# A change to a kernel

A Trainium2 kernel in raw Bass. Each change is traced through the code before it is run; then its result is given, and at the end why.

## The inputs

From the reference program:

~~~python
kernel_name = 'mk_prb_d1_jaxref_r8_2dfa84'
_drawn_inputs = setup_inputs
def setup_inputs(seed: int=0):
    np.random.seed(seed)
    _w = jnp.asarray
    def _L0_attn_setup():
        import jax, jax.numpy as jnp
        import numpy as np
        D_INNER, DT_RANK, D_STATE = (256, 64, 16)
        B_SZ, L = (2, 128)
        key = jax.random.key(seed)
        ks = jax.random.split(key, 4)
        x = jax.random.normal(ks[0], (B_SZ, L, D_INNER), dtype=jnp.float32)
        W_xproj = jax.random.normal(ks[1], (DT_RANK + 2 * D_STATE, D_INNER), dtype=jnp.float32) * (1.0 / np.sqrt(D_INNER))
        W_dt = jax.random.normal(ks[2], (D_INNER, DT_RANK), dtype=jnp.float32) * (1.0 / np.sqrt(DT_RANK))
        b_dt = jax.random.normal(ks[3], (D_INNER,), dtype=jnp.float32) * 0.01
        A_log = jnp.log(jnp.broadcast_to(jnp.arange(1, D_STATE + 1, dtype=jnp.float32), (D_INNER, D_STATE)))
        D = jnp.ones((D_INNER,), dtype=jnp.float32)
        return {'x': x, 'W_xproj': W_xproj, 'W_dt': W_dt, 'b_dt': b_dt, 'A_log': A_log, 'D': D}
    _L0_attn_in = _L0_attn_setup()
    def _L0_ffn_setup():
        import jax, jax.numpy as jnp
        import numpy as np
        B, S, H = (2, 128, 256)
        E, K = (8, 2)
        F = 176
        FS = 704
        NORM_TOPK = False
        def _swiglu(x, wg, wu, wd):
            return jax.nn.silu(x @ wg) * (x @ wu) @ wd
        key = jax.random.key(seed)
        ks = jax.random.split(key, 9)
        s = 0.02
        return {'hidden_states': jax.random.normal(ks[0], (B, S, H), dtype=jnp.float32), 'Wr': jax.random.normal(ks[1], (H, E), dtype=jnp.float32) * s, 'Wg': jax.random.normal(ks[2], (E, H, F), dtype=jnp.float32) * s, 'Wu': jax.random.normal(ks[3], (E, H, F), dtype=jnp.float32) * s, 'Wd': jax.random.normal(ks[4], (E, F, H), dtype=jnp.float32) * s, 'Sg': jax.random.normal(ks[5], (H, FS), dtype=jnp.float32) * s, 'Su': jax.random.normal(ks[6], (H, FS), dtype=jnp.float32) * s, 'Sd': jax.random.normal(ks[7], (FS, H), dtype=jnp.float32) * s, 'Wsg': jax.random.normal(ks[8], (H, 1), dtype=jnp.float32) * s}
    _L0_ffn_in = _L0_ffn_setup()
    _d = {'L0_attn_x': _L0_attn_in['x'], 'L0_attn_W_xproj': _L0_attn_in['W_xproj'], 'L0_attn_W_dt': _L0_attn_in['W_dt'], 'L0_attn_b_dt': _L0_attn_in['b_dt'], 'L0_attn_A_log': _L0_attn_in['A_log'], 'L0_attn_D': _L0_attn_in['D'], 'L0_ffn_Wr': _L0_ffn_in['Wr'], 'L0_ffn_Wg': _L0_ffn_in['Wg'], 'L0_ffn_Wu': _L0_ffn_in['Wu'], 'L0_ffn_Wd': _L0_ffn_in['Wd'], 'L0_ffn_Sg': _L0_ffn_in['Sg'], 'L0_ffn_Su': _L0_ffn_in['Su'], 'L0_ffn_Sd': _L0_ffn_in['Sd'], 'L0_ffn_Wsg': _L0_ffn_in['Wsg']}
    _x0 = _d['L0_attn_x']
    _d['L0_attn_x'] = jax.random.normal(jax.random.fold_in(jax.random.key(seed), 1), (2, 512, 256), dtype=_x0.dtype)
    del _x0
    return _d
def setup_inputs(seed=0):
    import zlib
    import numpy as np
    out = dict(_drawn_inputs(seed))
    spreads = {'L0_attn_D': (1.0, 0.6)}
    factors = {'L0_attn_b_dt': 36.513,
     'L0_ffn_Wr': 8.0,
     'L0_ffn_Wg': 8.0,
     'L0_ffn_Wu': 8.0,
     'L0_ffn_Wd': 8.0,
     'L0_ffn_Sg': 8.0,
     'L0_ffn_Su': 8.0,
     'L0_ffn_Sd': 8.0,
     'L0_ffn_Wsg': 8.0}
    for name, (base, spread) in spreads.items():
        noise = np.random.default_rng([zlib.crc32(name.encode()), seed]).standard_normal(out[name].shape)
        drawn = base * np.exp(spread * noise) if base else spread * noise
        out[name] = jnp.asarray(drawn.astype(out[name].dtype))
    for name, factor in factors.items():
        out[name] = (out[name] * factor).astype(out[name].dtype)
    return out
~~~

## The kernel

This version passes the check below.

~~~python
from contextlib import ExitStack
import concourse.bass as bass
from concourse import mybir
ALU = mybir.AluOpType
ACT = mybir.ActivationFunctionType
AX = mybir.AxisListType
F32 = mybir.dt.float32
F32R = mybir.dt.float32r
BF16 = mybir.dt.bfloat16
P = 128
NB = 2
L = 512
H = 256
KC = H // P
TB = L // P
NT = NB * TB
R = 64
N = 16
E = 8
FE = 176
FS = 704
F = FS + E * FE
TAIL = F - N * P
TOPK = 2
EPS = 1e-5
SM_R, SM_G, SM_C, SM_B, SM, SMP = 0, E, E + 1, E + 1 + N, E + 1 + 2 * N, 64
PARTS, STP = 3, 32
ROW_B, ROWS = 1 + E, 1 + E + N
SK = PARTS * STP
WARM = 16
DA, HT, GB, UB, ACC = 0, 2, 4, 5, 6
def build(nc, x, wgu, wgu_tail, wd, wsm, wdel, wdt, bdt, alog, dskip, consts, selectors, out):
    ctx = ExitStack()
    with ctx:
        def sb(name, shape, dt=F32):
            return ctx.enter_context(nc.sbuf_tensor(name, shape, dt))
        def sem(name):
            return ctx.enter_context(nc.semaphore(name))
        def sems(name, n):
            return [sem(f"{name}{k}") for k in range(n)]
        ps = ctx.enter_context(nc.psum_tensor("ps", [P, 8, 512], F32))
        xt = sb("xt", [P, NT, H])
        xn = sb("xn", [P, NT, H])
        yacc = sb("yacc", [P, NT, H])
        xnT = sb("xnT", [P, KC, NB * L])
        xh = sb("xh", [P, KC, NB * L], F32R)
        xl = sb("xl", [P, KC, NB * L], F32R)
        delta = sb("delta", [P, KC, NB * L])
        u = sb("u", [P, KC, NB * L])
        soft = sb("soft", [P, KC, NB * L])
        dtr = sb("dtr", [R, NB, L])
        wsm_s = sb("wsm_s", [P, KC, SM])
        wdel_s = sb("wdel_s", [P, KC, R])
        wdt_s = sb("wdt_s", [R, KC, P])
        bdt_s = sb("bdt_s", [P, KC])
        dsk_s = sb("dsk_s", [P, KC])
        A = sb("A", [P, KC * N])
        dd = sb("dd", [P, KC, P])
        warm = sb("warm", [P, L], BF16)
        con = sb("con", [P, P + E * E])
        ident = con[:, 0:P]
        lower = con[:, P:P + E * E].rearrange("p (a b) -> p a b", a=E)
        sel = sb("sel", [SK, N * P + F], BF16)
        stats = sb("stats", [P, NT, 6])
        mv = sb("mv", [P, NT, 2])
        ve = sb("ve", [P, NT])
        sd = sb("sd", [P, NT])
        rs = sb("rs", [P, NT])
        rt = sb("rt", [P, NT])
        nm = sb("nm", [P, NT])
        sm = sb("sm", [P, NT, SM_B])
        rmx = sb("rmx", [P, NT])
        lg = sb("lg", [P, NT, E + 1])
        eg = sb("eg", [P, NT, E + 1])
        rsum = sb("rsum", [P, NT, 2])
        pr = sb("pr", [P, NT, E])
        beats = sb("beats", [P, TB, E, E])
        ties = sb("ties", [P, TB, E, E])
        rank = sb("rank", [P, TB, E])
        zt = sb("zt", [P, NT, PARTS, STP])
        zh = sb("zh", [P, TB, ROWS], BF16)
        stack = sb("stack", [SK, 1 + NB, L], BF16)
        bb = sb("bb", [P, 2, L])
        bx = sb("bx", [P, 2, KC, L])
        h = sb("h", [P, 2, KC, L])
        th = sb("th", [P, 2, L])
        us = sb("us", [P, 2, L])
        cb = sb("cb", [P, 2, L])
        ag = sb("ag", [P, 2, L])
        hid = sb("hid", [P, 2, L])
        wg_r = sb("wg_r", [P, 2, 2, KC, P])
        wg_h = sb("wg_h", [P, 2, 2, KC, P], F32R)
        wg_l = sb("wg_l", [P, 2, 2, KC, P], F32R)
        wd_r = sb("wd_r", [P, 2, H])
        x_in = sems("x_in", NB)
        con_in, wsm_in, wdel_in, wdt_in = map(sem, ("con_in", "wsm_in", "wdel_in", "wdt_in"))
        bdt_in, alog_in, dsk_in, sel_in = map(sem, ("bdt_in", "alog_in", "dsk_in", "sel_in"))
        wg_in = sems("wg_in", 2)
        wd_in = sems("wd_in", 2)
        stored = sem("stored")
        dve_chain = sem("dve_chain")
        act_chain = sem("act_chain")
        ve_ready = sem("ve_ready")
        sd_ready = sem("sd_ready")
        nm_ready = sem("nm_ready")
        xn_dve = sem("xn_dve")
        xn_act = sem("xn_act")
        xnT_ps = sem("xnT_ps")
        xnT_ready = sems("xnT_ready", KC)
        xh_ready = sem("xh_ready")
        xl_ready = sem("xl_ready")
        sm_ps = sem("sm_ps")
        dtr_ps = sem("dtr_ps")
        dtr_first = sem("dtr_first")
        dtr_ready = sem("dtr_ready")
        z_ps = sem("z_ps")
        z_abs = sem("z_abs")
        z_pos = sem("z_pos")
        soft_ready = sem("soft_ready")
        delta_ready = sem("delta_ready")
        u_pool = sem("u_pool")
        u_dve = sem("u_dve")
        dd_ready = sem("dd_ready")
        warm_ready = sem("warm_ready")
        zt_zero = sem("zt_zero")
        A_exp = sem("A_exp")
        A_ready = sem("A_ready")
        lg_ready = sem("lg_ready")
        eg_ready = sem("eg_ready")
        zt_ready = sem("zt_ready")
        zt_ps = sem("zt_ps")
        sm_copied = sem("sm_copied")
        stack_ready = sem("stack_ready")
        b_ps = sem("b_ps")
        b_copied = sem("b_copied")
        bx_ready = sem("bx_ready")
        c_ps = sem("c_ps")
        c_copied = sem("c_copied")
        dA_ready = sem("dA_ready")
        scanned = sem("scanned")
        hT_ready = sem("hT_ready")
        y_added = sem("y_added")
        wh_ready = sem("wh_ready")
        wl_first = sems("wl_first", 2)
        wl_ready = sem("wl_ready")
        g_ready = sem("g_ready")
        u_ready = sem("u_ready")
        tanh_ready = sem("tanh_ready")
        us_ready = sem("us_ready")
        ag_ready = sem("ag_ready")
        q_ready = sem("q_ready")
        hid_ready = sem("hid_ready")
        down_done = sem("down_done")
        y_final = sem("y_final")
        TURNED, FULL = (0, HT), (0, HT)
        LOW, SMALL = (GB, HT), (UB, HT + 1)
        TURNED_PARTS = (ACC + 1, UB, GB)
        STACK_B, STACK_C = (0, 2), (1, 2)
        hT = ps[:, HT:HT + 2, :].rearrange("p a (j d) -> p (a j) d", d=H)
        acc = ps[:, ACC:ACC + 2, :].rearrange("p a (j d) -> p (a j) d", d=H)
        def tiles(b):
            return slice(TB * b, TB * b + TB)
        def tokens(b):
            return slice(L * b, L * b + L)
        def state(b, n0, i):
            return N * b + n0 + 2 * i
        def chunk(b, n0, i):
            return (N + 1) * b + n0 + 2 * i
        def chunk_slot(b, n0):
            return ((N + 1) * b + n0) % 2
        def chunk_use(b, n0, i):
            return ((N + 1) * b + n0) // 2 + i + 1
        def after(b, n0):
            return (b, n0 + 1) if n0 < N else (b + 1, 0)
        def rows_of(n0):
            return P if n0 < N else TAIL
        def steps(eng, b, step, between=lambda b, n0: None):
            for n0 in range(2):
                step(b, n0, 0)
                between(b, n0)
            with eng.Fori(0, N // 2 - 2) as i:
                step(b, 2, i)
                step(b, 3, i)
            for n0 in range(N - 2, N + 1):
                step(b, n0, 0)
                between(b, n0)
        block = ctx.enter_context(nc.Block())
        @block.sync
        def _(sp):
            xv = x.rearrange("(t p) d -> p t d", p=P)
            ov = out.rearrange("(t p) d -> p t d", p=P)
            sp.dma_start(xt[:, tiles(0), :], xv[:, tiles(0), :]).then_inc(x_in[0], 16)
            sp.dma_start(con[:, :], consts).then_inc(con_in, 16)
            sp.dma_start(wdel_s[:, :, :], wdel).then_inc(wdel_in, 16)
            sp.dma_start(wsm_s[:, :, :], wsm).then_inc(wsm_in, 16)
            sp.dma_start(wdt_s[:, :, :], wdt).then_inc(wdt_in, 16)
            def load_gate_up(b, n0, i):
                m, slot = chunk(b, n0, i), chunk_slot(b, n0)
                if b == 0 and n0 in (2, 3):
                    sp.wait_ge(wl_first[slot], 1)
                elif not (b == 0 and n0 < 2):
                    sp.wait_ge(wl_ready, m - 3)
                if n0 == N:
                    sp.dma_start(wg_r[:, slot, :, :, 0:TAIL], wgu_tail).then_inc(wg_in[slot], 16)
                else:
                    src = wgu[bass.ds(n0 + 2 * i, 1)].rearrange("a p g k f -> (a p) g k f")
                    sp.dma_start(wg_r[:, slot, :, :, :], src).then_inc(wg_in[slot], 16)
            def load_down(b, n0, i):
                m, slot = chunk(b, n0, i), chunk_slot(b, n0)
                if not (b == 0 and n0 < 2):
                    sp.wait_ge(down_done, m - 1)
                if n0 == N:
                    sp.dma_start(wd_r[0:TAIL, slot, :], wd[N * P:F, :]).then_inc(wd_in[slot], 16)
                else:
                    sp.dma_start(wd_r[:, slot, :], wd[bass.ds((n0 + 2 * i) * P, P), :]).then_inc(wd_in[slot], 16)
            def store(b):
                for k in range(2):
                    t = slice(TB * b + 2 * k, TB * b + 2 * k + 2)
                    sp.wait_ge(y_final, 2 * b + k + 1)
                    sp.dma_start(ov[:, t, :], yacc[:, t, :]).then_inc(stored, 16)
            load_gate_up(0, 0, 0)
            sp.dma_start(xt[:, tiles(1), :], xv[:, tiles(1), :]).then_inc(x_in[1], 16)
            for b in range(NB):
                for n0 in range(4):
                    if (b, n0) != (0, 0):
                        load_gate_up(b, n0, 0)
                    if n0 > 0:
                        load_down(b, n0 - 1, 0)
                    elif b:
                        load_down(b - 1, N, 0)
                with sp.Fori(0, N // 2 - 2) as i:
                    for n0 in (4, 5):
                        load_gate_up(b, n0, i)
                        load_down(b, n0 - 1, i)
                load_gate_up(b, N, 0)
                load_down(b, N - 1, 0)
            load_down(NB - 1, N, 0)
            for b in range(NB):
                store(b)
            sp.wait_ge(stored, 16 * 2 * NB)
        @block.gpsimd
        def _(pool):
            def low_x(b):
                c = tokens(b)
                pool.wait_ge(xh_ready, b + 1)
                pool.tensor_tensor(xl[:, :, c], xnT[:, :, c], xh[:, :, c].bitcast(F32), ALU.subtract)\
                    .then_inc(xl_ready, 1)
            def low_w(n0):
                pool.wait_ge(wh_ready, n0 + 1)
                pool.tensor_tensor(wg_l[:, n0, :, :, :], wg_r[:, n0, :, :, :],
                                   wg_h[:, n0, :, :, :].bitcast(F32), ALU.subtract).then_inc(wl_first[n0], 1)
            def drift(b, kcs):
                c = tokens(b)
                pool.wait_ge(delta_ready, KC * b + kcs.stop)
                pool.tensor_tensor(u[:, kcs, c], delta[:, kcs, c], xnT[:, kcs, c], ALU.mult).then_inc(u_pool, 1)
            def drive(b, n0, i):
                s = state(b, n0, i)
                slot = n0 % 2
                pool.wait_ge(b_copied, s + 1)
                if not (b == 0 and n0 < 2):
                    pool.wait_ge(scanned, KC * (s - 1))
                if n0 == 0:
                    pool.wait_ge(u_pool, b + 1)
                    pool.wait_ge(u_dve, 1)
                bs = bb[:, slot, :]
                pool.tensor_tensor(bx[:, slot, :, :], u[:, :, tokens(b)],
                                   bs[:, None, :].to_broadcast([P, KC, L]), ALU.mult).then_inc(bx_ready, 1)
            def weigh(b, n0, i):
                m, slot, r = chunk(b, n0, i), chunk_slot(b, n0), rows_of(n0)
                pool.wait_ge(us_ready, m + 1)
                pool.wait_ge(c_copied, m + 1)
                pool.tensor_tensor(us[0:r, slot, :], us[0:r, slot, :], cb[0:r, slot, :], ALU.mult)\
                    .then_inc(q_ready, 1)
            def hidden(b, n0, i):
                m, slot, r = chunk(b, n0, i), chunk_slot(b, n0), rows_of(n0)
                pool.wait_ge(q_ready, m + 1)
                pool.wait_ge(ag_ready, m + 1)
                if not (b == 0 and n0 < 2):
                    pool.wait_ge(down_done, m - 1)
                pool.tensor_tensor(hid[0:r, slot, :], ag[0:r, slot, :], us[0:r, slot, :], ALU.mult)\
                    .then_inc(hid_ready, 1)
            def step(b, n0, i):
                nb, nn = after(b, n0)
                weighs_first = not (b == 0 and n0 == 0)
                if weighs_first:
                    weigh(b, n0, i)
                if nn < N and nb < NB:
                    drive(nb, nn, i)
                if not weighs_first:
                    weigh(b, n0, i)
                hidden(b, n0, i)
            def between(b, n0):
                if b + 1 < NB and n0 == 1:
                    low_x(b + 1)
                if b + 1 < NB and n0 == N - 2:
                    drift(b + 1, slice(0, KC))
            pool.memset(warm[:, :], 0.0).then_inc(warm_ready, 1)
            pool.memset(zt[:, :, :, :], 0.0).then_inc(zt_zero, 1)
            low_w(0)
            low_x(0)
            low_w(1)
            drift(0, slice(0, 1))
            drive(0, 0, 0)
            for b in range(NB):
                steps(pool, b, step, between)
        @block.scalar
        def _(act):
            act.dma_start(sel[:, :], selectors).then_inc(sel_in, 16)
            act.dma_start(A[:, :], alog).then_inc(alog_in, 16)
            act.dma_start(bdt_s[:, :], bdt).then_inc(bdt_in, 16)
            act.dma_start(dsk_s[:, :], dskip).then_inc(dsk_in, 16)
            def root(b):
                act.wait_ge(ve_ready, b + 1)
                act.activation(sd[:, tiles(b)], ve[:, tiles(b)], ACT.Sqrt).then_inc(sd_ready, 1)
            def normalise():
                act.wait_ge(nm_ready, 1)
                for t in range(2, 4):
                    act.activation(xn[:, t, :], xt[:, t, :], ACT.Identity, bias=nm[:, t:t + 1], scale=rs[:, t:t + 1])\
                       .then_inc(xn_act, 1)
            def turned_x(b):
                act.wait_ge(xnT_ps, b + 1)
                act.activation(xnT[:, 1, tokens(b)], ps[:, TURNED[b] + 1, :], ACT.Copy).then_inc(xnT_ready[1], 1)
            def low_rank(b):
                act.wait_ge(dtr_ps, b + 1)
                act.activation(dtr[:, b, :], ps[0:R, LOW[b], :], ACT.Copy).then_inc(dtr_ready, 1)
            def high_x(b):
                for kc in range(KC):
                    act.wait_ge(xnT_ready[kc], b + 1)
                act.activation(xh[:, :, tokens(b)], xnT[:, :, tokens(b)], ACT.Copy).then_inc(xh_ready, 1)
            def make_stack(k):
                act.wait_ge(zt_ps, k + 1)
                act.activation(stack[:, k, :], ps[0:SK, TURNED_PARTS[k], :], ACT.Copy).then_inc(stack_ready, 1)
            def high_w(b, n0, i):
                m, slot = chunk(b, n0, i), chunk_slot(b, n0)
                w = slice(0, rows_of(n0))
                act.wait_ge(wg_in[slot], 16 * chunk_use(b, n0, i))
                if not (b == 0 and n0 < 2):
                    act.wait_ge(g_ready, m - 1)
                act.activation(wg_h[:, slot, :, :, w], wg_r[:, slot, :, :, w], ACT.Copy).then_inc(wh_ready, 1)
            def soft_abs(b):
                for kc in range(KC):
                    act.wait_ge(z_ps, KC * b + kc + 1)
                    act.activation(soft[:, kc, tokens(b)], ps[:, FULL[b] + kc, :], ACT.Abs,
                                   bias=bdt_s[:, kc:kc + 1]).then_inc(z_abs, 1)
            def soft_exp(b):
                c = soft[:, :, tokens(b)]
                act.wait_ge(z_abs, KC * (b + 1))
                act.activation(c, c, ACT.Exp, scale=-1.0).then_inc(act_chain, 1)
            def soft_log(b):
                act.wait_ge(act_chain, b + 1)
                for kc in range(KC):
                    c = soft[:, kc, tokens(b)]
                    act.activation(c, c, ACT.Ln, bias=1.0).then_inc(soft_ready, 1)
            def router_exp(b):
                act.wait_ge(lg_ready, b + 1)
                act.activation(eg[:, tiles(b), :], lg[:, tiles(b), :], ACT.Exp).then_inc(eg_ready, 1)
            def b_copy(b, n0, i):
                s = state(b, n0, i)
                act.wait_ge(b_ps, s + 1)
                if not (b == 0 and n0 < 2):
                    act.wait_ge(bx_ready, s - 1)
                act.activation(bb[:, n0 % 2, :], ps[:, UB, :], ACT.Copy).then_inc(b_copied, 1)
            def decay(b, n0, i, kc):
                s = state(b, n0, i)
                if n0 == 0:
                    act.wait_ge(delta_ready, KC * b + kc + 1)
                if b == 0 and n0 == 0:
                    act.wait_ge(A_ready, 1)
                else:
                    act.wait_ge(scanned, KC * (s - 1) + kc + 1)
                n = n0 + 2 * i
                act.activation(ps[:, DA + kc, :], delta[:, kc, tokens(b)], ACT.Exp,
                               scale=A[:, bass.ds(kc * N + n, 1)]).then_inc(dA_ready, 1)
            def c_copy(b, n0, i):
                m, slot, r = chunk(b, n0, i), chunk_slot(b, n0), rows_of(n0)
                act.wait_ge(c_ps, m + 1)
                if not (b == 0 and n0 < 2):
                    act.wait_ge(q_ready, m - 1)
                act.activation(cb[0:r, slot, :], ps[0:r, UB, :], ACT.Copy).then_inc(c_copied, 1)
            def halve_up(b, n0, i):
                m, slot, r = chunk(b, n0, i), chunk_slot(b, n0), rows_of(n0)
                act.wait_ge(u_ready, m + 1)
                if not (b == 0 and n0 < 2):
                    act.wait_ge(hid_ready, m - 1)
                act.activation(us[0:r, slot, :], ps[0:r, UB, :], ACT.Copy, scale=0.5).then_inc(us_ready, 1)
            def tanh(b, n0, i):
                m, slot, r = chunk(b, n0, i), chunk_slot(b, n0), rows_of(n0)
                act.wait_ge(g_ready, m + 1)
                if not (b == 0 and n0 < 2):
                    act.wait_ge(ag_ready, m - 1)
                act.activation(th[0:r, slot, :], ps[0:r, GB, :], ACT.Tanh, scale=0.5).then_inc(tanh_ready, 1)
            def step(b, n0, i):
                nb, nn = after(b, n0)
                scans = nn < N and nb < NB
                if b == 0 and n0 == 0:
                    c_copy(b, n0, i)
                    for kc in range(KC):
                        decay(nb, nn, i, kc)
                    c_copy(nb, nn, i)
                    return
                if nb < NB:
                    high_w(nb, nn, i)
                halve_up(b, n0, i)
                if scans:
                    decay(nb, nn, i, 0)
                tanh(b, n0, i)
                if scans:
                    b_copy(nb, nn, i)
                    decay(nb, nn, i, 1)
                if nb < NB:
                    c_copy(nb, nn, i)
            def between(b, n0):
                if b + 1 < NB and n0 == 0:
                    high_x(b + 1)
                    soft_exp(b + 1)
                if b + 1 < NB and n0 == 1:
                    router_exp(b + 1)
                if b + 1 < NB and n0 == N - 2:
                    soft_log(b + 1)
                    make_stack(2)
            root(0)
            high_w(0, 0, 0)
            normalise()
            turned_x(0)
            high_x(0)
            high_w(0, 1, 0)
            root(1)
            act.wait_ge(alog_in, 16)
            act.activation(A[:, :], A[:, :], ACT.Exp).then_inc(A_exp, 1)
            act.wait_ge(bdt_in, 16)
            soft_abs(0)
            soft_exp(0)
            router_exp(0)
            soft_log(0)
            make_stack(0)
            halve_up(0, 0, 0)
            turned_x(1)
            b_copy(0, 0, 0)
            tanh(0, 0, 0)
            for kc in range(KC):
                decay(0, 0, 0, kc)
            low_rank(1)
            b_copy(0, 1, 0)
            make_stack(1)
            soft_abs(1)
            for b in range(NB):
                steps(act, b, step, between)
        @block.vector
        def _(dve):
            chain = [0]
            def link(ins):
                chain[0] += 1
                ins.then_inc(dve_chain, 1)
                dve.wait_ge(dve_chain, chain[0])
            def moments(b):
                t = tiles(b)
                dve.wait_ge(x_in[b], 16)
                for k in range(TB * b, TB * b + TB):
                    last = dve.bn_stats(stats[:, k, :], xt[:, k, :])
                link(last)
                for k in range(TB * b, TB * b + TB):
                    last = dve.bn_aggr(mv[:, k, :], stats[:, k, :])
                link(last)
                dve.tensor_scalar(ve[:, t], mv[:, t, 1], EPS, None, ALU.add).then_inc(ve_ready, 1)
            def roots(b):
                t = tiles(b)
                dve.wait_ge(sd_ready, b + 1)
                link(dve.reciprocal(rs[:, t], sd[:, t]))
                link(dve.tensor_tensor(rt[:, t], rs[:, t], rs[:, t], ALU.mult))
                link(dve.tensor_tensor(rt[:, t], rt[:, t], ve[:, t], ALU.mult))
                link(dve.tensor_scalar(rt[:, t], rt[:, t], -0.5, 1.5, ALU.mult, ALU.add))
                link(dve.tensor_tensor(rs[:, t], rs[:, t], rt[:, t], ALU.mult))
                dve.scalar_tensor_tensor(nm[:, t], mv[:, t, 0], -1.0, rs[:, t], ALU.mult, ALU.mult)\
                   .then_inc(nm_ready, 1)
            def normalise(b, count):
                for k in range(TB * b, TB * b + count):
                    dve.tensor_scalar(xn[:, k, :], xt[:, k, :], mv[:, k, 0:1], rs[:, k:k + 1],
                                      ALU.subtract, ALU.mult).then_inc(xn_dve, 1)
            def turned_x(b):
                dve.wait_ge(xnT_ps, b + 1)
                dve.tensor_copy(xnT[:, 0, tokens(b)], ps[:, TURNED[b], :]).then_inc(xnT_ready[0], 1)
            def parts(b, rows):
                t, w = tiles(b), rows.stop - rows.start
                link(dve.tensor_copy(zh[:, :, 0:w], zt[:, t, 0, rows]))
                link(dve.tensor_tensor(zt[:, t, 1, rows], zt[:, t, 0, rows], zh[:, :, 0:w], ALU.subtract))
                link(dve.tensor_copy(zh[:, :, 0:w], zt[:, t, 1, rows]))
                dve.tensor_tensor(zt[:, t, 2, rows], zt[:, t, 1, rows], zh[:, :, 0:w], ALU.subtract)\
                   .then_inc(zt_ready, 1)
            def positive(b):
                for kc in range(KC):
                    dve.wait_ge(z_abs, KC * b + kc + 1)
                    dve.tensor_scalar(delta[:, kc, tokens(b)], ps[:, FULL[b] + kc, :], bdt_s[:, kc:kc + 1], 0.0,
                                      ALU.add, ALU.max).then_inc(z_pos, 1)
            def make_delta(b):
                for kc in range(KC):
                    c = delta[:, kc, tokens(b)]
                    dve.wait_ge(soft_ready, KC * b + kc + 1)
                    dve.wait_ge(z_pos, KC * b + kc + 1)
                    dve.tensor_tensor(c, c, soft[:, kc, tokens(b)], ALU.add).then_inc(delta_ready, 1)
            def copy_small(b):
                t = tiles(b)
                dve.wait_ge(sm_ps, TB * (b + 1))
                small = ps[:, SMALL[b], 0:TB * SMP].rearrange("p (t c) -> p t c", c=SMP)
                dve.tensor_copy(zt[:, t, 0, ROW_B:ROWS], small[:, :, SM_B:SM])
                dve.tensor_copy(sm[:, t, :], small[:, :, 0:SM_B]).then_inc(sm_copied, 1)
            def logits(b):
                t = tiles(b)
                dve.wait_ge(sm_copied, b + 1)
                link(dve.tensor_reduce(rmx[:, t], sm[:, t, SM_R:SM_R + E], AX.X, ALU.max))
                dve.tensor_tensor(lg[:, t, 0:E], sm[:, t, SM_R:SM_R + E], rmx[:, t, None].to_broadcast([P, TB, E]),
                                  ALU.subtract)
                dve.tensor_scalar(lg[:, t, E], sm[:, t, SM_G], -1.0, 80.0, ALU.mult, ALU.min).then_inc(lg_ready, 1)
            def route(b):
                t = tiles(b)
                dve.wait_ge(eg_ready, b + 1)
                dve.tensor_reduce(rsum[:, t, 0], eg[:, t, 0:E], AX.X, ALU.add)
                link(dve.tensor_scalar(rsum[:, t, 1], eg[:, t, E], 1.0, None, ALU.add))
                link(dve.reciprocal(rsum[:, t, :], rsum[:, t, :]))
                if b == 0:
                    dve.wait_ge(zt_ps, 1)
                dve.tensor_copy(zt[:, t, 0, 0], rsum[:, t, 1])
                link(dve.tensor_tensor(pr[:, t, :], eg[:, t, 0:E], rsum[:, t, 0:1].to_broadcast([P, TB, E]),
                                       ALU.mult))
                other = pr[:, t, None, :].to_broadcast([P, TB, E, E])
                own = pr[:, t, :, None].to_broadcast([P, TB, E, E])
                dve.tensor_tensor(beats[:, :, :, :], other, own, ALU.is_gt)
                link(dve.tensor_tensor(ties[:, :, :, :], other, own, ALU.is_equal))
                link(dve.tensor_tensor(ties[:, :, :, :], ties[:, :, :, :],
                                       lower[:, None, :, :].to_broadcast([P, TB, E, E]), ALU.mult))
                link(dve.tensor_tensor(beats[:, :, :, :], beats[:, :, :, :], ties[:, :, :, :], ALU.add))
                link(dve.tensor_reduce(rank[:, :, :], beats[:, :, :, :], AX.X, ALU.add))
                link(dve.scalar_tensor_tensor(zt[:, t, 0, 1:1 + E], rank[:, :, :], float(TOPK), pr[:, t, :],
                                              ALU.is_lt, ALU.mult))
                parts(b, slice(0, ROWS) if b else slice(0, ROW_B))
            def low_w(b, n0, i):
                m, slot = chunk(b, n0, i), chunk_slot(b, n0)
                w = slice(0, rows_of(n0))
                dve.wait_ge(wh_ready, m + 1)
                dve.tensor_tensor(wg_l[:, slot, :, :, w], wg_r[:, slot, :, :, w],
                                  wg_h[:, slot, :, :, w].bitcast(F32), ALU.subtract).then_inc(wl_ready, 1)
            def scan(b, n0, i):
                s, slot = state(b, n0, i), n0 % 2
                dve.wait_ge(bx_ready, s + 1)
                if not (b == 0 and n0 < 2):
                    dve.wait_ge(hT_ready, s - 1)
                for kc in range(KC):
                    dve.wait_ge(dA_ready, KC * s + kc + 1)
                    dve.tensor_tensor_scan(h[:, slot, kc, :], ps[:, DA + kc, :], bx[:, slot, kc, :], 0.0,
                                           ALU.mult, ALU.add).then_inc(scanned, 1)
            def add_y(b, n0, i):
                s = state(b, n0, i)
                n = n0 + 2 * i
                dve.wait_ge(hT_ready, s + 1)
                if n0 > 0:
                    dve.wait_ge(y_added, s)
                before = xt if n0 == 0 else yacc
                for j in range(TB):
                    t = TB * b + j
                    last = dve.scalar_tensor_tensor(yacc[:, t, :], hT[:, j, :], sm[:, t, bass.ds(SM_C + n, 1)],
                                                    before[:, t, :], ALU.mult, ALU.add)
                last.then_inc(y_added, 1)
            def silu(b, n0, i):
                m, slot, r = chunk(b, n0, i), chunk_slot(b, n0), rows_of(n0)
                dve.wait_ge(tanh_ready, m + 1)
                if not (b == 0 and n0 < 2):
                    dve.wait_ge(hid_ready, m - 1)
                dve.scalar_tensor_tensor(ag[0:r, slot, :], th[0:r, slot, :], 1.0, ps[0:r, GB, :],
                                         ALU.add, ALU.mult).then_inc(ag_ready, 1)
            def finish(b):
                dve.wait_ge(y_added, N * (b + 1))
                dve.wait_ge(down_done, (N + 1) * (b + 1))
                for k in range(2):
                    t = slice(TB * b + 2 * k, TB * b + 2 * k + 2)
                    dve.tensor_tensor(yacc[:, t, :], yacc[:, t, :], acc[:, 2 * k:2 * k + 2, :], ALU.add)\
                       .then_inc(y_final, 1)
            def step(b, n0, i):
                nb, nn = after(b, n0)
                if n0 < N:
                    scan(b, n0, i)
                if n0 > 0:
                    add_y(b, n0 - 1, i)
                if nb < NB and not (b == 0 and n0 == 0):
                    low_w(nb, nn, i)
                silu(b, n0, i)
            def between(b, n0):
                if b and n0 == 0:
                    finish(b - 1)
                if b + 1 < NB and n0 == 0:
                    positive(b + 1)
                    logits(b + 1)
                if b + 1 < NB and n0 == N - 2:
                    route(b + 1)
                    make_delta(b + 1)
            moments(0)
            roots(0)
            normalise(0, 2)
            dve.wait_ge(con_in, 16)
            dve.wait_ge(dsk_in, 16)
            for kc in range(KC):
                last = dve.tensor_scalar(dd[:, kc, :], ident, dsk_s[:, kc:kc + 1], None, ALU.mult)
            last.then_inc(dd_ready, 1)
            turned_x(0)
            moments(1)
            dve.wait_ge(dtr_ps, 1)
            dve.tensor_copy(dtr[:, 0, :], ps[0:R, LOW[0], :]).then_inc(dtr_first, 1)
            roots(1)
            normalise(1, TB)
            dve.wait_ge(A_exp, 1)
            dve.tensor_scalar(A[:, :], A[:, :], -1.0, None, ALU.mult).then_inc(A_ready, 1)
            dve.wait_ge(zt_zero, 1)
            copy_small(0)
            logits(0)
            parts(0, slice(ROW_B, ROWS))
            dve.wait_ge(bdt_in, 16)
            positive(0)
            make_delta(0)
            dve.wait_ge(delta_ready, KC)
            dve.tensor_tensor(u[:, 1, tokens(0)], delta[:, 1, tokens(0)], xnT[:, 1, tokens(0)], ALU.mult)\
               .then_inc(u_dve, 1)
            turned_x(1)
            route(0)
            copy_small(1)
            for b in range(NB):
                steps(dve, b, step, between)
            finish(NB - 1)
        @block.tensor
        def _(pe):
            def turn_x(b):
                for j in range(TB):
                    if b == 0 and j >= 2:
                        pe.wait_ge(xn_act, j - 1)
                    else:
                        pe.wait_ge(xn_dve, 2 * b + j + 1)
                    for kc in range(KC):
                        last = pe.transpose(ps[:, TURNED[b] + kc, j * P:(j + 1) * P],
                                            xn[:, TB * b + j, kc * P:(kc + 1) * P], ident)
                last.then_inc(xnT_ps, 1)
            def low_rank(b):
                for kc in range(KC):
                    pe.wait_ge(xnT_ready[kc], b + 1)
                    last = pe.matmul(ps[0:R, LOW[b], :], wdel_s[:, kc, :], xnT[:, kc, tokens(b)],
                                     start=kc == 0, stop=kc == KC - 1)
                last.then_inc(dtr_ps, 1)
            def full_rank(b):
                pe.wait_ge(dtr_ready if b else dtr_first, 1)
                for kc in range(KC):
                    pe.matmul(ps[:, FULL[b] + kc, :], wdt_s[:, kc, :], dtr[:, b, :], start=True, stop=True)\
                      .then_inc(z_ps, 1)
            def small(b, first, stop):
                for j in range(first, stop):
                    t = TB * b + j
                    for kc in range(KC):
                        last = pe.matmul(ps[:, SMALL[b], SMP * j:SMP * j + SM], xnT[:, kc, t * P:(t + 1) * P],
                                         wsm_s[:, kc, :], start=kc == 0, stop=kc == KC - 1)
                    last.then_inc(sm_ps, 1)
            def turn_parts(k):
                b = (0, 0, 1)[k]
                pe.wait_ge(zt_ready, k + 1)
                for j in range(TB):
                    last = pe.transpose(ps[0:SK, TURNED_PARTS[k], j * P:(j + 1) * P],
                                        zt[:, TB * b + j, :, :].rearrange("p a c -> p (a c)"), ident)
                last.then_inc(zt_ps, 1)
            def spread_b(b, n0, i):
                n = n0 + 2 * i
                if n0 == 0:
                    pe.wait_ge(stack_ready, STACK_B[b] + 1)
                pe.matmul(ps[:, UB, :], sel[:, bass.ds(n * P, P)], stack[:, STACK_B[b], :],
                          start=True, stop=True).then_inc(b_ps, 1)
            def spread_c(b, n0, i):
                n, r = n0 + 2 * i, rows_of(n0)
                if n0 == 0:
                    pe.wait_ge(stack_ready, STACK_C[b] + 1)
                pe.matmul(ps[0:r, UB, :], sel[:, bass.ds(N * P + n * P, r)], stack[:, STACK_C[b], :],
                          start=True, stop=True).then_inc(c_ps, 1)
            def turn_h(b, n0, i):
                s, slot = state(b, n0, i), n0 % 2
                pe.wait_ge(scanned, KC * (s + 1))
                if b == 0 and n0 == 0:
                    pe.wait_ge(z_pos, KC * NB)
                else:
                    pe.wait_ge(y_added, s)
                for j in range(TB):
                    for kc in range(KC):
                        last = pe.transpose(hT[:, j, kc * P:(kc + 1) * P], h[:, slot, kc, j * P:(j + 1) * P], ident)
                last.then_inc(hT_ready, 1)
            def project(b, n0, which):
                slot = chunk_slot(b, n0)
                bank, done = ((GB, g_ready), (UB, u_ready))[which]
                c = tokens(b)
                for kc in range(KC):
                    for k, (w, xs) in enumerate(((wg_h, xh), (wg_h, xl), (wg_l, xh))):
                        last = pe.matmul(ps[:, bank, :], w[:, slot, which, kc, :], xs[:, kc, c],
                                         start=kc == 0 and k == 0, stop=kc == KC - 1 and k == 2)
                last.then_inc(done, 1)
            def skip(b):
                if b:
                    pe.wait_ge(y_final, 2 * b)
                else:
                    pe.wait_ge(dd_ready, 1)
                    pe.wait_ge(stack_ready, 1)
                for j in range(TB):
                    for kc in range(KC):
                        pe.matmul(acc[:, j, kc * P:(kc + 1) * P], xnT[:, kc, (TB * b + j) * P:(TB * b + j + 1) * P],
                                  dd[:, kc, :], start=kc == 0 and j % 2 == 0, stop=True, skip_group_check=True)
            def down(b, n0, i):
                m, slot, r = chunk(b, n0, i), chunk_slot(b, n0), rows_of(n0)
                pe.wait_ge(hid_ready, m + 1)
                pe.wait_ge(wd_in[slot], 16 * chunk_use(b, n0, i))
                for j in range(TB):
                    last = pe.matmul(acc[:, j, :], hid[0:r, slot, j * P:(j + 1) * P], wd_r[0:r, slot, :],
                                     start=False, stop=True, skip_group_check=True)
                last.then_inc(down_done, 1)
            def up_gate(b, n0, i):
                m, slot = chunk(b, n0, i), chunk_slot(b, n0)
                if n0 == 0:
                    pe.wait_ge(xl_ready, b + 1)
                if b == 0 and n0 < 2:
                    pe.wait_ge(wl_first[slot], 1)
                else:
                    pe.wait_ge(wl_ready, m - 1)
                project(b, n0, 1)
                if b == 0 and n0 == 0:
                    turn_parts(0)
                else:
                    pe.wait_ge(ag_ready, m)
                project(b, n0, 0)
            def step(b, n0, i):
                m = chunk(b, n0, i)
                nb, nn = after(b, n0)
                scans = nn < N and nb < NB
                if not (b == 0 and n0 == 0):
                    pe.wait_ge(c_copied, m + 1)
                    up_gate(b, n0, i)
                    pe.wait_ge(us_ready, m + 1)
                    if scans:
                        spread_b(nb, nn, i)
                    if n0 > 0:
                        if b and n0 == 1:
                            skip(b)
                        down(b, n0 - 1, i)
                    else:
                        down(b - 1, N, 0)
                    if nb < NB:
                        if scans:
                            pe.wait_ge(b_copied, state(nb, nn, i) + 1)
                        spread_c(nb, nn, i)
                if n0 < N:
                    turn_h(b, n0, i)
            def between(b, n0):
                if b + 1 < NB and n0 == N - 2:
                    pe.wait_ge(ag_ready, chunk(b, n0, 0) + 1)
                    turn_parts(2)
                    pe.wait_ge(stack_ready, 3)
            def wake(count):
                for k in range(count):
                    pe.matmul(ps[:, ACC + 1, :], warm[:, 0:P], warm[:, :], start=True, stop=True)
            pe.wait_ge(warm_ready, 1)
            wake(WARM)
            pe.wait_ge(con_in, 16)
            turn_x(0)
            wake(3)
            pe.wait_ge(wdel_in, 16)
            low_rank(0)
            pe.wait_ge(wsm_in, 16)
            small(0, 0, 2)
            pe.wait_ge(wdt_in, 16)
            full_rank(0)
            small(0, 2, TB)
            turn_x(1)
            pe.wait_ge(sm_copied, 1)
            up_gate(0, 0, 0)
            pe.wait_ge(sel_in, 16)
            pe.wait_ge(us_ready, 1)
            spread_b(0, 0, 0)
            skip(0)
            low_rank(1)
            pe.wait_ge(b_copied, 1)
            spread_b(0, 1, 0)
            small(1, 0, TB)
            pe.wait_ge(b_copied, 2)
            turn_parts(1)
            pe.wait_ge(sm_copied, 2)
            full_rank(1)
            spread_c(0, 0, 0)
            pe.wait_ge(c_copied, 1)
            spread_c(0, 1, 0)
            for b in range(NB):
                steps(pe, b, step, between)
            down(NB - 1, N, 0)
def kernel(L0_attn_x, L0_attn_W_xproj, L0_attn_W_dt, L0_attn_b_dt, L0_attn_A_log, L0_attn_D, L0_ffn_Wr,
           L0_ffn_Wg, L0_ffn_Wu, L0_ffn_Wd, L0_ffn_Sg, L0_ffn_Su, L0_ffn_Sd, L0_ffn_Wsg):
    import ml_dtypes
    import numpy as np
    import concourse.bacc as bacc
    from concourse.bass_utils import run_bass_kernel_spmd
    def f(a):
        return np.asarray(a)
    wx = f(L0_attn_W_xproj)
    gate = np.concatenate([f(L0_ffn_Sg), f(L0_ffn_Wg).transpose(1, 0, 2).reshape(H, E * FE)], axis=1)
    up = np.concatenate([f(L0_ffn_Su), f(L0_ffn_Wu).transpose(1, 0, 2).reshape(H, E * FE)], axis=1)
    gu = np.stack([gate, up]).reshape(2, KC, P, F).transpose(2, 0, 1, 3)
    consts = np.concatenate([np.eye(P, dtype=np.float32),
                             np.tile(np.tril(np.ones((E, E), np.float32), -1).reshape(1, E * E), (P, 1))], axis=1)
    unit = np.arange(F)
    owner = np.where(unit < FS, 0, 1 + (unit - FS) // FE)
    picked = np.concatenate([np.repeat(ROW_B + np.arange(N), P), owner])
    selectors = (np.arange(SK)[:, None] % STP == picked[None, :]).astype(ml_dtypes.bfloat16)
    arrays = {
        "x": f(L0_attn_x).reshape(NB * L, H),
        "wgu": gu[..., :N * P].reshape(P, 2, KC, N, P).transpose(3, 0, 1, 2, 4),
        "wgu_tail": gu[..., N * P:],
        "wd": np.concatenate([f(L0_ffn_Sd), f(L0_ffn_Wd).reshape(E * FE, H)], axis=0),
        "wsm": np.concatenate([f(L0_ffn_Wr), f(L0_ffn_Wsg), wx[R + N:].T, wx[R:R + N].T], axis=1).reshape(KC, P, SM).transpose(1, 0, 2),
        "wdel": wx[:R].T.reshape(KC, P, R).transpose(1, 0, 2),
        "wdt": f(L0_attn_W_dt).T.reshape(R, KC, P),
        "bdt": f(L0_attn_b_dt).reshape(KC, P).T,
        "alog": f(L0_attn_A_log).reshape(KC, P, N).transpose(1, 0, 2).reshape(P, KC * N),
        "dskip": f(L0_attn_D).reshape(KC, P).T,
        "consts": consts,
        "selectors": selectors,
    }
    arrays = {k: np.ascontiguousarray(v) for k, v in arrays.items()}
    nc = bacc.Bacc("TRN2", target_bir_lowering=False, num_devices=1)
    args = {k: nc.dram_tensor(k, v.shape, mybir.dt.from_np(v.dtype), kind="ExternalInput").ap()
            for k, v in arrays.items()}
    args["out"] = nc.dram_tensor("out", (NB * L, H), F32, kind="ExternalOutput").ap()
    build(nc, **args)
    r = run_bass_kernel_spmd(nc, [arrays], core_ids=[0])
    return r.results[0]["out"].reshape(NB, L, H)
~~~

## The check

Each version is built for the chip and then run in the instruction-level simulator with its race detector on. The run must end, and the outputs must be finite and agree with the reference within bounds. A version can fail by a data race, a semaphore race, a deadlock, NaN or inf, wrong values, a read of memory that it has not written, or a refusal by the build. The simulator fills memory that was never written with NaN and refuses most reads of bytes that still belong to an earlier tile.

## Change 1, to the kernel above

~~~diff
--- before.py
+++ after.py
@@ -154,7 +154,7 @@
         y_final = sem("y_final")
         TURNED, FULL = (0, HT), (0, HT)
         LOW, SMALL = (GB, HT), (UB, HT + 1)
-        TURNED_PARTS = (ACC + 1, UB, GB)
+        TURNED_PARTS = (ACC + 1, UB, DA)
         STACK_B, STACK_C = (0, 2), (1, 2)
         hT = ps[:, HT:HT + 2, :].rearrange("p a (j d) -> p (a j) d", d=H)
         acc = ps[:, ACC:ACC + 2, :].rearrange("p a (j d) -> p (a j) d", d=H)
@@ -290,9 +290,9 @@
                     weigh(b, n0, i)
                 hidden(b, n0, i)
             def between(b, n0):
-                if b + 1 < NB and n0 == 1:
+                if b + 1 < NB and n0 == N - 2:
                     low_x(b + 1)
-                if b + 1 < NB and n0 == N - 2:
+                if b + 1 < NB and n0 == N - 1:
                     drift(b + 1, slice(0, KC))
             pool.memset(warm[:, :], 0.0).then_inc(warm_ready, 1)
             pool.memset(zt[:, :, :, :], 0.0).then_inc(zt_zero, 1)
@@ -400,7 +400,11 @@
                     return
                 if nb < NB:
                     high_w(nb, nn, i)
+                if b + 1 < NB and n0 == N - 1:
+                    soft_log(b + 1)
                 halve_up(b, n0, i)
+                if b + 1 < NB and n0 == N:
+                    make_stack(2)
                 if scans:
                     decay(nb, nn, i, 0)
                 tanh(b, n0, i)
@@ -411,13 +415,10 @@
                     c_copy(nb, nn, i)
             def between(b, n0):
                 if b + 1 < NB and n0 == 0:
+                    router_exp(b + 1)
+                if b + 1 < NB and n0 == 1:
                     high_x(b + 1)
                     soft_exp(b + 1)
-                if b + 1 < NB and n0 == 1:
-                    router_exp(b + 1)
-                if b + 1 < NB and n0 == N - 2:
-                    soft_log(b + 1)
-                    make_stack(2)
             root(0)
             high_w(0, 0, 0)
             normalise()
@@ -525,13 +526,14 @@
                 own = pr[:, t, :, None].to_broadcast([P, TB, E, E])
                 dve.tensor_tensor(beats[:, :, :, :], other, own, ALU.is_gt)
                 link(dve.tensor_tensor(ties[:, :, :, :], other, own, ALU.is_equal))
+            def select(b):
+                t = tiles(b)
                 link(dve.tensor_tensor(ties[:, :, :, :], ties[:, :, :, :],
                                        lower[:, None, :, :].to_broadcast([P, TB, E, E]), ALU.mult))
                 link(dve.tensor_tensor(beats[:, :, :, :], beats[:, :, :, :], ties[:, :, :, :], ALU.add))
                 link(dve.tensor_reduce(rank[:, :, :], beats[:, :, :, :], AX.X, ALU.add))
                 link(dve.scalar_tensor_tensor(zt[:, t, 0, 1:1 + E], rank[:, :, :], float(TOPK), pr[:, t, :],
                                               ALU.is_lt, ALU.mult))
-                parts(b, slice(0, ROWS) if b else slice(0, ROW_B))
             def low_w(b, n0, i):
                 m, slot = chunk(b, n0, i), chunk_slot(b, n0)
                 w = slice(0, rows_of(n0))
@@ -581,6 +583,8 @@
                     add_y(b, n0 - 1, i)
                 if nb < NB and not (b == 0 and n0 == 0):
                     low_w(nb, nn, i)
+                if b + 1 < NB and n0 == N - 1:
+                    make_delta(b + 1)
                 silu(b, n0, i)
             def between(b, n0):
                 if b and n0 == 0:
@@ -588,9 +592,12 @@
                 if b + 1 < NB and n0 == 0:
                     positive(b + 1)
                     logits(b + 1)
+                if b + 1 < NB and n0 == 1:
+                    route(b + 1)
                 if b + 1 < NB and n0 == N - 2:
-                    route(b + 1)
-                    make_delta(b + 1)
+                    select(b + 1)
+                if b + 1 < NB and n0 == N - 1:
+                    parts(b + 1, slice(0, ROWS))
             moments(0)
             roots(0)
             normalise(0, 2)
@@ -619,6 +626,8 @@
                .then_inc(u_dve, 1)
             turned_x(1)
             route(0)
+            select(0)
+            parts(0, slice(0, ROW_B))
             copy_small(1)
             for b in range(NB):
                 steps(dve, b, step, between)
@@ -721,7 +730,9 @@
                 project(b, n0, 1)
                 if b == 0 and n0 == 0:
                     turn_parts(0)
-                else:
+                if b + 1 < NB and n0 == N:
+                    turn_parts(2)
+                if not (b == 0 and n0 == 0):
                     pe.wait_ge(ag_ready, m)
                 project(b, n0, 0)
             def step(b, n0, i):
@@ -746,11 +757,6 @@
                         spread_c(nb, nn, i)
                 if n0 < N:
                     turn_h(b, n0, i)
-            def between(b, n0):
-                if b + 1 < NB and n0 == N - 2:
-                    pe.wait_ge(ag_ready, chunk(b, n0, 0) + 1)
-                    turn_parts(2)
-                    pe.wait_ge(stack_ready, 3)
             def wake(count):
                 for k in range(count):
                     pe.matmul(ps[:, ACC + 1, :], warm[:, 0:P], warm[:, :], start=True, stop=True)
@@ -772,7 +778,6 @@
             pe.wait_ge(sel_in, 16)
             pe.wait_ge(us_ready, 1)
             spread_b(0, 0, 0)
-            skip(0)
             low_rank(1)
             pe.wait_ge(b_copied, 1)
             spread_b(0, 1, 0)
@@ -782,10 +787,11 @@
             pe.wait_ge(sm_copied, 2)
             full_rank(1)
             spread_c(0, 0, 0)
+            skip(0)
             pe.wait_ge(c_copied, 1)
             spread_c(0, 1, 0)
             for b in range(NB):
-                steps(pe, b, step, between)
+                steps(pe, b, step)
             down(NB - 1, N, 0)
 def kernel(L0_attn_x, L0_attn_W_xproj, L0_attn_W_dt, L0_attn_b_dt, L0_attn_A_log, L0_attn_D, L0_ffn_Wr,
            L0_ffn_Wg, L0_ffn_Wu, L0_ffn_Wd, L0_ffn_Sg, L0_ffn_Su, L0_ffn_Sd, L0_ffn_Wsg):
~~~

### Trace

1. Hunks in order.
- `TURNED_PARTS[2]`: bank GB (4) becomes DA (0).
- Pool `between`: `low_x(1)` moves from n0=1 to n0=14, `drift(1)` from 14 to 15.
- ACT `step`: `soft_log(1)` enters at n0=15 after `high_w`; `make_stack(2)` enters at n0=16 after `halve_up`.
- ACT `between`: `router_exp(1)` at n0=0; `high_x(1)`, `soft_exp(1)` at n0=1.
- DVE: `route` is split into `route`, `select`, `parts` (beats, ties, rank, zt, zh, dve_chain, zt_ready).
- DVE `step`: `make_delta(1)` at n0=15 before `silu`. DVE `between`: route at 1, select at 14, parts at 15. The prologue calls all three for batch 0.
- PE `up_gate`: `turn_parts(2)` at (0,16) between the two projects; PE `between` removed with its two waits; `skip(0)` moved after `spread_c(0,0,0)`.

2. Bank 0 before `turn_parts(2)`. Does a decay or scan of batch 0 still use it? In ACT step (0,14) the pair (nb,nn) is (0,15), so state 15 is decayed there. In step (0,15), nn=16 makes `scans` false and no decay is written. The last reader is `scan(0,15)`. PE step (0,15) ends in `turn_h(0,15)` with `pe.wait_ge(scanned, KC * (s + 1))`, which is 32, all scans of the batch. PE reaches step (0,16) after that wait, so bank 0 is idle. FULL[1] and TURNED[1] are HT, not 0.

3. Bank 0 after the transpose. `make_stack(2)` waits `zt_ps` at 3 and reads `ps[0:96, 0, :]`. ACT's next instruction is `decay(1,0,0,0)`, whose waits are delta_ready 3 and scanned 31; it writes the same bank. Does the write overtake the read? Both are ACTIVATEs on one queue, which the Trainium skill (TensorE page) calls strict FIFO for ScalarE. The successor's overlap is about 93 ns in its page, yet this is a write after a read, with both streaming 512 columns in the same order, so a column is read before the later instruction can write it. No data pass from one to the other. The PE write is ordered before the ACT write by the `zt_ps` wait. DVE touches the bank next in `scan(1,0)`, after dA_ready 33. This remains the narrowest access, with no added semaphore.

4. Removed PE waits. `ag_ready` at 15 protected GB; `up_gate(0,15)` still has `pe.wait_ge(ag_ready, m)` with m=15 before its gate project. `stack_ready` at 3 guarded the readers; `spread_b(1,0)` and `spread_c(1,0)` each wait `STACK_B[b] + 1` = `STACK_C[b] + 1` = 3. Closed.

5. Is there a cycle around n0=15 and 16? ACT step (0,15): `high_w(0,16)` needs g_ready 15, the gate project of chunk 14, earlier on PE. `soft_log(1)` needs act_chain 2, from `soft_exp(1)` in `between(0,1)`. Then halve_up(15), tanh(15), c_copy(16).
DVE step (0,15): scan 15, add_y 14, `low_w(0,16)` on wh_ready 17, then make_delta on soft_ready 3 and 4 and z_pos 4. These come before ACT's halve_up, so they do not need silu(15). Then silu(15) on tanh_ready 16, and parts brings zt_ready to 3.
PE step (0,15): ag_ready 15 comes from silu(14); us_ready 16 comes after soft_log; `turn_h(0,15)` needs y_added 15, which add_y(14) gives before low_w. No return edge.

6. Step (0,16). PE: c_copied 17 from ACT step 15, wl_ready 15, project up, u_ready 17, then zt_ready 3, which DVE gives before its own step 16. `zt_ps` becomes 3; ag_ready 16 is silu(15); gate project gives g_ready 17.
ACT: `high_w(1,0)` needs g_ready 16 (chunk 15); halve_up needs u_ready 17, issued before the transpose; make_stack gives stack_ready 3; decay; tanh; b_copy needs b_ps 17. PE's spread_b needs us_ready 17 and stack_ready 3, both already given. Could PE and ACT wait on each other here? ACT waits on zt_ps, PE's gate waits only on DVE; closed.

7. Pool. `low_x(1)` after step 14 needs xh_ready 2 from `high_x(1)` at ACT n0=1. Its first reader is `up_gate(1,0)` with `pe.wait_ge(xl_ready, b + 1)`. `drift(1)` needs delta_ready 4, from step 5. `drive(1,0)` in step (0,16) needs u_pool 2, and Pool has issued drift before it; b_copied 17 depends on PE and ACT only, since us_ready comes without Pool's chunk 16. hid_ready 16 for `down(0,15)` was given in Pool step 15.

8. `router_exp(1)` at ACT n0=0 waits lg_ready 2. DVE gives it after scan(0,0), silu(0,0), `positive(1)` and `logits(1)`. Those need dA_ready 2, tanh_ready 1, z_abs 4 and sm_copied 2, all from work issued earlier. ACT step (0,0) sends both c_copies before the wait, so PE is not held either. eg_ready 2 then serves `route(1)` at n0=1.

9. The split route. Do beats, ties and pr survive from n0=1 to 14? Nothing between writes them; low_w, scan, add_y and silu use other tensors. The ties instruction is still inside `link`, and beats was issued ahead of it on the same queue. Select writes zt columns 1 to 8 with a link; parts then reads rows 0 to 24, with column 0 from route and 9 to 24 from `copy_small(1)`. Remaining rows were zeroed by Pool's memset. Chain numbers are Python counts, and no `link` lies inside the `Fori`. Batch 0 runs the same sequence in the prologue, and zt_ready counts 1, 2, 3 as `turn_parts(k)` expects.

10. `skip(0)` later. It still waits dd_ready 1 and stack_ready 1, so bank 7's `make_stack(0)` read is complete. Between the old and new place PE writes UB (5), HT (2) and HT+1 (3), not 6 or 7. The first `down(0,0)` is in step (0,1), after skip, so the `start` flag still precedes all accumulation into those banks.

11. Batch 0's soft buffer: `soft_exp(1)` waits z_abs 4 and runs after `soft_abs(1)`; `positive(1)` reads PSUM, not soft, so its later place is harmless. `turn_h(0,0)` still waits z_pos 4 for HT. With b=1 every new guard `b + 1 < NB` is false, so nothing repeats.

12. Weighing: no fault was met. The riskiest new access is the transpose into bank DA and ACT's decay over it. Its entry is closed by `pe.wait_ge(scanned, KC * (s + 1))` at 32, and its exit by ACT's in-order read then write after `zt_ps` 3. The forecast is a pass; the residual doubt is the unsemaphored same-engine write after read.

Verdict before the run: it passes the check (chance of passing: 88 in 100).

### Result

The version failed with a data race.

~~~text
RaceCondition: Single-core race (core 0)
WRITE(ps) without proper synchronization with prior op READ(ps) which is Activation instruction #145, but this WRITE is only synchronized with Activation instructions through #142.
Prior Instruction I-625 : ACT Activation wait:S[zt_ps]>=3 out=[dt.bfloat16@stack_set+1024:[[1536, 96], [1, 512]]] in=[dt.float32@ps_set:[[4096, 96], [1, 512]], 0, 1, 0] func=ActivationFunctionType.Copy  update:S[stack_ready]++1
Current Instruction I-628 : ACT Activation wait:S[scanned]>=31 out=[dt.float32@ps_set:[[4096, 128], [1, 512]]] in=[dt.float32@delta_set+512:[[2048, 128], [1, 512]], 0, dt.float32@A_set:[[32, 128], [1, 1]], 0] func=ActivationFunctionType.Exp  update:S[dA_ready]++1
~~~

## Trying a fix

The message pairs two ACT instructions on bank 0. I-625, the prior read, is `make_stack(2)`: it waits `zt_ps` 3, reads 96 partitions by 512 columns, and raises `stack_ready` to 3. I-628, the current write, is `decay(1,0,0,0)`: state 16 and kc 0 make its wait `scanned` 2*(16-1)+0+1 = 31. Neither that nor `delta_ready` 3 covers the read, so ACT is known only through #142 and #145 is left open. Changing `TURNED_PARTS[2]` from `GB` to `DA` set this off; step 3 accepted queue order as enough. A repair can make ACT wait for the read's completion. `stack_ready` 3 signals exactly that. Placed after `make_stack(2)`, the wait runs once and leaves the other decays alone; kc 1 writes bank 1.

~~~diff
--- before.py
+++ after.py
@@ -406,4 +406,5 @@
                 if b + 1 < NB and n0 == N:
                     make_stack(2)
+                    act.wait_ge(stack_ready, 3)
                 if scans:
                     decay(nb, nn, i, 0)
~~~

The third `stack_ready` increment comes from `make_stack(2)` itself, so ACT resumes only after the read of bank 0 and `decay(1,0,0,0)` follows it. No cycle arises: the read needs `zt_ps` 3, which PE gives after `zt_ready` 3 and before its gate project. No increment is added, so other counts hold. PE's own entry to bank 0 is covered by `scanned` 32. What remains is a later fault hidden by this one. Chance of passing: 91 in 100.

The patched version passed the check.

The run confirms that the added wait ends the reported race, and the check found no second fault behind it; the patched version was not run on a chip. The patch cures the fault: ACT starts the decay only after its own copy has finished. It gives up the overlap of those two instructions and keeps the rest of the change. The printed code shows no other place that needs the same mend.

## Why change 1 failed

The rule behind the message: even within one engine, here ACT, a compute instruction's write needs a wait that follows from the completion of an earlier read of the same bytes, or of a later compute instruction on that engine, or an explicit drain between the two. The passing kernel read bank GB there, and PE's `pe.wait_ge(stack_ready, 3)` guarded its reuse. Chip harm is unclear (not run): the Trainium skill (TensorE, ScalarE and VectorE pages) gives strict FIFO, an ACTIVATE overlap, and stale same-engine reads after writes.

The trace in hindsight. Step 3 reached the right pair and closed it wrongly. It argued that "a column is read before the later instruction can write it". That column-by-column timing was assumed. Strict FIFO gives issue order on ACT, and the overlap that the step itself cited means that the first instruction need not be complete when the second begins. Step 12 repeated the argument as "in-order read then write" and named the missing semaphore as residual doubt.

The printed code showed the convention. `soft_log` waits on `act_chain` for ACT's own earlier output, and ACT's earlier read of bank 1 in `turned_x(0)` is followed by `high_x(0)`, which waits on `xnT_ready[1]` before any decay writes that bank. The patched version gives bank 0 a wait of the same kind.

The counts recomputed in steps 2, 5 and 6 hold. Step 9 also leans on queue order for `beats`, but a `link` wait does stand between its write and its next reader.

Step 4 closed the removed PE wait too soon: it said that `stack_ready` at 3 "guarded the readers" of the stack, but that wait also kept PE from overwriting the transposed bank before `make_stack(2)` had read it. With the bank moved to DA, the overwriter is ACT's decay, and that half of the guard was not replaced.

Slips in two steps did not decide the result. Step 7 says that `b_copied` 17 "depends on PE and ACT only", yet PE's `turn_parts(2)` also waits on DVE's `zt_ready` 3. Step 11 speaks of the "later place" of `positive(1)`, which the diff leaves at n0=0, and the soft buffer that it discusses is batch 1's.

To carry over. When a read is moved to bytes that the same engine writes next, look in front of the write for an explicit drain, or for a wait that follows from the completion of the read, or of a later compute instruction on that engine; strict FIFO on ScalarE does not satisfy this race check.
